# Reordering of weight loading and centring, batch routing, table building and PE warm-up across the engine streams of the fused conv and MoE kernel

A Trainium2 kernel in raw Bass, reviewed for correctness before it was run.

## The reference

~~~python
import numpy as np
import jax
import jax.numpy as jnp
def _softmax(x, axis=-1):
    return jax.nn.softmax(x, axis=axis)
def _gelu(x):
    return jax.nn.gelu(x, approximate=True)
def _silu(x):
    return jax.nn.silu(x)
def _sigmoid(x):
    return jax.nn.sigmoid(x)
def _layernorm(x, axis=-1, eps=1e-05):
    m = jnp.mean(x, axis=axis, keepdims=True)
    v = jnp.var(x, axis=axis, keepdims=True)
    return (x - m) / jnp.sqrt(v + eps)
def _scatter_add(tgt, idx, src, axis=0):
    return tgt.at[idx].add(src)
def _segment_sum(src, seg, n):
    return jax.ops.segment_sum(src, seg, n)
kernel_name = 'mk_metaformer_d1_conv_nhwc512_r4_15d77f'
def setup_inputs(seed: int=0):
    np.random.seed(seed)
    _w = jnp.asarray
    def _rec_inputs():
        import jax
        import jax.numpy as jnp
        _gk = jax.random.key(seed)
        x = -0.000125 + 0.9999 * jax.random.normal(jax.random.fold_in(_gk, 1), (16, 16, 16, 128), jnp.float32)
        return x
    x = _rec_inputs()
    def _L0_conv_setup():
        import jax, jax.numpy as jnp
        import numpy as np
        GROUPS = 8
        STRIDES = (1, 1)
        DILATION = (1, 1)
        key = jax.random.key(seed)
        k1, k2, k3 = jax.random.split(key, 3)
        inputs = jax.random.normal(k1, (16, 16, 16, 128), dtype=jnp.float32)
        kernel = jax.random.normal(k2, (3, 3, 128 // GROUPS, 128), dtype=jnp.float32) * 0.05
        bias = jax.random.normal(k3, (128,), dtype=jnp.float32) * 0.05
        return {'inputs': inputs, 'kernel': kernel, 'bias': bias}
    _L0_conv_all = _L0_conv_setup()
    _L0_conv_in = {k: v for k, v in _L0_conv_all.items() if k in ('kernel', 'bias')}
    del _L0_conv_all
    def _L0_ffn_setup():
        import jax, jax.numpy as jnp
        import numpy as np
        B, S, D, H, E, K = (2, 512, 128, 256, 8, 2)
        def _moe(x, router_w, w_gate, w_up, w_down):
            bsz, seq, d = x.shape
            flat = x.reshape(-1, d)
            logits = flat @ router_w.T
            topk_vals, topk_idx = jax.lax.top_k(logits, K)
            topk_w = jax.nn.softmax(topk_vals, axis=-1)
            s = flat.shape[0]
            dense_w = jnp.zeros((s, E), dtype=flat.dtype).at[jnp.arange(s)[:, None], topk_idx].add(topk_w)
            g = jnp.einsum('sd,edh->esh', flat, w_gate)
            u = jnp.einsum('sd,edh->esh', flat, w_up)
            y = jnp.einsum('esh,ehd->esd', jax.nn.silu(g) * u, w_down)
            out = jnp.einsum('esd,se->sd', y, dense_w)
            return out.reshape(bsz, seq, d)
        key = jax.random.key(seed)
        k1, k2, k3, k4, k5 = jax.random.split(key, 5)
        return {'x': jax.random.normal(k1, (B, S, D), dtype=jnp.float32), 'router_w': jax.random.normal(k2, (E, D), dtype=jnp.float32) * D ** (-0.5), 'w_gate': jax.random.normal(k3, (E, D, H), dtype=jnp.float32) * D ** (-0.5), 'w_up': jax.random.normal(k4, (E, D, H), dtype=jnp.float32) * D ** (-0.5), 'w_down': jax.random.normal(k5, (E, H, D), dtype=jnp.float32) * H ** (-0.5)}
    _L0_ffn_all = _L0_ffn_setup()
    _L0_ffn_in = {k: v for k, v in _L0_ffn_all.items() if k in ('router_w', 'w_gate', 'w_up', 'w_down')}
    del _L0_ffn_all
    return {'x': x, 'L0_conv_kernel': _L0_conv_in['kernel'], 'L0_conv_bias': _L0_conv_in['bias'], 'L0_ffn_router_w': _L0_ffn_in['router_w'], 'L0_ffn_w_gate': _L0_ffn_in['w_gate'], 'L0_ffn_w_up': _L0_ffn_in['w_up'], 'L0_ffn_w_down': _L0_ffn_in['w_down']}
def reference(x, L0_conv_kernel, L0_conv_bias, L0_ffn_router_w, L0_ffn_w_gate, L0_ffn_w_up, L0_ffn_w_down):
    import jax
    import jax.numpy as jnp
    def _L0_conv_ref(inputs, kernel, bias):
        import jax, jax.numpy as jnp
        import numpy as np
        GROUPS = 8
        STRIDES = (1, 1)
        DILATION = (1, 1)
        out = jax.lax.conv_general_dilated(inputs, kernel, window_strides=STRIDES, padding='SAME', rhs_dilation=DILATION, dimension_numbers=('NHWC', 'HWIO', 'NHWC'), feature_group_count=GROUPS)
        out = out + bias
        return jax.nn.relu(out)
    def _L0_ffn_ref(x, router_w, w_gate, w_up, w_down):
        import jax, jax.numpy as jnp
        import numpy as np
        B, S, D, H, E, K = (2, 512, 128, 256, 8, 2)
        def _moe(x, router_w, w_gate, w_up, w_down):
            bsz, seq, d = x.shape
            flat = x.reshape(-1, d)
            logits = flat @ router_w.T
            topk_vals, topk_idx = jax.lax.top_k(logits, K)
            topk_w = jax.nn.softmax(topk_vals, axis=-1)
            s = flat.shape[0]
            dense_w = jnp.zeros((s, E), dtype=flat.dtype).at[jnp.arange(s)[:, None], topk_idx].add(topk_w)
            g = jnp.einsum('sd,edh->esh', flat, w_gate)
            u = jnp.einsum('sd,edh->esh', flat, w_up)
            y = jnp.einsum('esh,ehd->esd', jax.nn.silu(g) * u, w_down)
            out = jnp.einsum('esd,se->sd', y, dense_w)
            return out.reshape(bsz, seq, d)
        return _moe(x, router_w, w_gate, w_up, w_down)
    def _gn(v, G=32, eps=1e-05):
        B_, H_, W_, C_ = v.shape
        g = v.reshape(B_, H_, W_, G, C_ // G)
        m = jnp.mean(g, axis=(1, 2, 4), keepdims=True)
        s = jnp.var(g, axis=(1, 2, 4), keepdims=True)
        return ((g - m) / jnp.sqrt(s + eps)).reshape(v.shape)
    def _ln_c(v, eps=1e-06):
        m = jnp.mean(v, axis=-1, keepdims=True)
        s = jnp.var(v, axis=-1, keepdims=True)
        return (v - m) / jnp.sqrt(s + eps)
    def _ln_t(v, eps=1e-05):
        m = jnp.mean(v, axis=-1, keepdims=True)
        s = jnp.var(v, axis=-1, keepdims=True)
        return (v - m) / jnp.sqrt(s + eps)
    def _to_tokens(v):
        B_, H_, W_, C_ = v.shape
        return v.reshape(B_, H_ * W_, C_)
    def _from_tokens(t, like):
        return t.reshape(like.shape)
    x = x + _L0_conv_ref(_ln_c(x), L0_conv_kernel, L0_conv_bias)
    t = _to_tokens(x)
    t = t + _L0_ffn_ref(_ln_t(t), L0_ffn_router_w, L0_ffn_w_gate, L0_ffn_w_up, L0_ffn_w_down)
    x = _from_tokens(t, x)
    return x
_drawn_inputs = setup_inputs
def setup_inputs(seed=0):
    import zlib
    import numpy as np
    out = dict(_drawn_inputs(seed))
    spreads = {}
    factors = {}
    for name, (base, spread) in spreads.items():
        noise = np.random.default_rng([zlib.crc32(name.encode()), seed]).standard_normal(out[name].shape)
        drawn = base * np.exp(spread * noise) if base else spread * noise
        out[name] = jnp.asarray(drawn.astype(out[name].dtype))
    for name, factor in factors.items():
        out[name] = (out[name] * factor).astype(out[name].dtype)
    return out
~~~

## The kernel before

This version passed the check below.

Parts that the change does not touch are left out, as marked.

~~~python
from contextlib import ExitStack
import numpy as np
import concourse.bass as bass
from concourse import mybir
ALU = mybir.AluOpType
ACT = mybir.ActivationFunctionType
AX = mybir.AxisListType
F32 = mybir.dt.float32
F32R = mybir.dt.float32r
BF16 = mybir.dt.bfloat16
U32 = mybir.dt.uint32
I32 = mybir.dt.int32
P = 128
IMG, HH, WW = 2, 16, 16
PAIRS = HH // 2
N = IMG * HH * WW
TT = N // P
CHUNKS = 8
TOK = CHUNKS * N
E = 8
H = 256
GROUPS = 8
GC = P // GROUPS
CH = 2
HC = P // CH
HG = GROUPS // CH
BANDS = 2 * 3
EPS_CONV, EPS_FFN = 1e-6, 1e-5
BATCHES = [(n, n + 1) for n in range(CHUNKS)]
LAST = len(BATCHES) - 1
EARLY = 4
BATCH_OF = [b for b, (c0, c1) in enumerate(BATCHES) for _ in range(c0, c1)]
BT = TT
CAP = TOK + P
NULL = E * CAP
EARLY_TOK = BATCHES[EARLY][1] * N
T1 = -(-(EARLY_TOK - (E - 1) * (P - 1)) // P)
TILES = (TOK + (E - 1) * (P - 1)) // P
TA = TILES - T1
TILES += (T1 + TA + TILES) % 2
U1, U2, U3 = T1 // 2, (T1 + TA) // 2, (T1 + TA + TILES) // 2
UNITS = U3
X_GROUPS = [(0, 1), (1, 2), (2, 4), (4, 6), (6, 8)]
META = P
RSTD, WA, WB, SLOT_A, SLOT_B, TOKEN = (META + i for i in range(6))
ROW_A = META + 6
ACC = ROW_A
ROW_B = ROW_A + P
WROW = 2 * 2 * H + 2 * P
RING = 8
NOWHERE = 1 << 20
ROUND = 12582912.0
def metaformer_moe(nc, x_rows, x_pairs, conv_k, conv_b, router, gate_up_w, down_w, out):
    zsa = nc.dram_tensor("zsa", [NULL + P, ROW_A], F32, kind="Internal").ap()
    zsb = nc.dram_tensor("zsb", [NULL + P, ROW_B], F32, kind="Internal").ap()
    with ExitStack() as ctx:
        def sb(name, shape, dt=F32):
            return ctx.enter_context(nc.sbuf_tensor(name, shape, dt))
        def sem(name):
            return ctx.enter_context(nc.semaphore(name))
# ... lines 61 to 118 left out
        def bank(name, cols=N):
            return ctx.enter_context(nc.psum_tensor(name, [P, cols], F32))
# ... lines 121 to 126 left out
        ps_gu = [ps_gu0[:], ps_gu1[:]]
        ps_y = [ps_y0[:], ps_y1[:]]
        ps_rw = ps_gu0[:, 0:CH * E]
        ps_table = ps_z[:, 2 * P:N]
        ps_c = [ps_t[0], ps_t[1], ps_h[:], ps_y1[:]] * 2
        ps_route = [(ps_h[:], ps_y1[:])[(b - LAST - 1) % 2] for b in range(len(BATCHES))]
        def logits_of(b):
            cols = (BATCHES[b][1] - BATCHES[b][0]) * TT * E
            return ps_route[b][:, 0:cols].rearrange("p (t e) -> p t e", e=E)
        def ranks_of(b):
            cols = ((BATCHES[b][1] - BATCHES[b][0]) * TT + 1) * 2 * E
            return ps_route[b][:, BT * E:BT * E + cols].rearrange("p (t e) -> p t e", e=2 * E)
        x_loaded = [sem(f"x_loaded{n}") for n in range(CHUNKS)]
        xp_loaded = [sem(f"xp_loaded{n}") for n in range(CHUNKS)]
        ck_loaded, bias_loaded, rw_loaded = sem("ck_loaded"), sem("bias_loaded"), sem("rw_loaded")
        ew_loaded = [sem(f"ew_loaded{e}") for e in range(E)]
        down_loaded = sem("down_loaded")
        ident_zeroed, ident_ready = sem("ident_zeroed"), sem("ident_ready")
        cmat_zeroed, cmat_ready, cmat2_ready = sem("cmat_zeroed"), sem("cmat_ready"), sem("cmat2_ready")
        neghalf_ready, pads_zeroed, consts_ready = sem("neghalf_ready"), sem("pads_zeroed"), sem("consts_ready")
        nulls_zeroed, nulls_ready = sem("nulls_zeroed"), sem("nulls_ready")
        upper_made, upper_ready, tri_made, iod_ready = (
            sem("upper_made"), sem("upper_ready"), sem("tri_made"), sem("iod_ready"))
        ids_ready, negbias_ready = sem("ids_ready"), sem("negbias_ready")
        rwc_ready, rwp_zeroed, rwp_ready = sem("rwc_ready"), sem("rwp_zeroed"), sem("rwp_ready")
        centred, w_hi_ready, w_lo_ready = sem("centred"), sem("w_hi_ready"), sem("w_lo_ready")
        bn1_ready, ve1_ready, rstd1_made, rstd1_ready = (
# ... lines 154 to 177 left out
        banded = "p (q j w) -> p q j w"
        block = ctx.enter_context(nc.Block())
        def through_ring(u):
            return 32 * (u // RING + 1)
        @block.sync
        def _(sp):
            def load_x(n):
                sp.dma_start(xt[:, n * TT:(n + 1) * TT, :], x_rows[n]).then_inc(x_loaded[n], 16)
            def load_xp(n):
                sp.dma_start(xp[:, n].rearrange("p h m -> p (h m)"), x_pairs[n]).then_inc(xp_loaded[n], 16)
            def load_gate_up(e):
                sp.dma_start(ew[:, e], gate_up_w[:, e]).then_inc(ew_loaded[e], 16)
            load_x(0)
            load_x(1)
            sp.dma_start(ckw[:], conv_k).then_inc(ck_loaded, 16)
            load_gate_up(0)
            load_gate_up(1)
            load_xp(0)
            load_x(2)
            load_gate_up(2)
            load_gate_up(3)
            load_x(3)
            load_gate_up(4)
            load_gate_up(5)
            load_xp(1)
            load_gate_up(6)
            load_gate_up(7)
            for n in range(4, CHUNKS):
                load_xp(n - 2)
                load_x(n)
            load_xp(CHUNKS - 2)
            load_xp(CHUNKS - 1)
            sp.dma_start(wall3[:, :, 4 * H:5 * H].bitcast(F32), down_w).then_inc(down_loaded, 16)
            sp.wait_ge(nulls_ready, 1)
            sp.dma_start(zsa[NULL:NULL + P, :], nulls[:, 0:ROW_A]).then_inc(null_tiles, 16)
            sp.dma_start(zsb[0:P, :], nulls[:]).then_inc(null_tiles, 16)
            def load_units(first, last, src, width, tab, row0, need0=None):
                held = 2 * (last - first)
# ... lines 216 to 218 left out
                for u in range(first, last):
                    if need0 is not None:
                        at = need0 + 2 * (u - first) + 1
                        need = sp.value_load(tab[0:1, at:at + 1], min_val=T1, max_val=T1 + TA)
                        sp.wait_ge(landed, need)
                    if u >= RING:
                        sp.wait_ge(stored[u % RING], through_ring(u - RING))
                    for s in range(2):
                        sp.dma_start(zt[:, u % RING, s, 0:width], src[bass.ds(rows[2 * (u - first) + s], P), :]
# ... lines 228 to 233 left out
            for n in range(BATCHES[EARLY][1]):
                sp.wait_ge(scattered[n], 16 * TT)
            sp.wait_ge(table_ready, 1)
            load_set(0, U1, zsa, ROW_A, tab1, T1)
            sp.wait_ge(regions_ready, 1)
            _, ends_at = nc.values_load_multi_w_load_instructions(
                base_i[0:1, :], engines=[mybir.EngineType.SP], min_val=0, max_val=NULL,
                skip_runtime_bounds_check_because="a region's count is at most all the tokens")
            for e in range(E - 1):
                sp.dma_start(zsa[bass.ds(ends_at[e], P), :], nulls[:, 0:ROW_A]).then_inc(a_padded, 16)
            for n in range(BATCHES[EARLY][1], CHUNKS):
                sp.wait_ge(scattered[n], 16 * TT)
            sp.wait_ge(null_tiles, 32)
            sp.wait_ge(a_padded, 16 * (E - 1))
            sp.wait_ge(table_ready, 2)
            load_set(U1, U1 + 4, zsa, ROW_A, tab2, 2 * TILES)
            for e in range(1, E):
                sp.dma_start(zsb[bass.ds(ends_at[E + e], P), :], nulls[:]).then_inc(b_padded, 16)
            load_set(U1 + 4, U2, zsa, ROW_A, tab2, 2 * TILES + 8)
            sp.wait_ge(b_padded, 16 * (E - 1))
            load_set(U2, U3, zsb, ROW_B, tab2, 3 * TILES, 4 * TILES)
            for u in range(UNITS - RING, UNITS):
                sp.wait_ge(stored[u % RING], through_ring(u))
        @block.tensor
        def _(pe):
            def keep_warm(times):
                for _ in range(times):
                    nc.tensor.matmul(ps_y1[:, 0:P], ident[:], ident[:], start=True, stop=True)
            def centre_router():
                pe.wait_ge(cmat2_ready, 1)
                pe.wait_ge(rw_loaded, 16)
                for h in range(CH):
                    last = nc.tensor.matmul(ps_rw[:, h * E:(h + 1) * E], cmat2[:, h].rearrange("p k c -> p (k c)"), rwt[:],
                                            start=True, stop=True)
                last.then_inc(rwc_ready, 1)
            def centre(e):
                pe.wait_ge(ew_loaded[e], 16)
                if e > 3:
                    pe.wait_ge(w_lo_ready, e - 3)
                nc.tensor.matmul(ps_c[e], cmat[:], ew[:, e], start=True, stop=True).then_inc(centred, 1)
            def transpose_x(n):
                pe.wait_ge(xn_ready, n + 1)
# ... lines 276 to 280 left out
                last.then_inc(xnT_ready, 1)
            def conv(n, h, bands=range(BANDS)):
                if bands[0] == 0:
                    if h == 0:
# ... lines 285 to 297 left out
            def rows_and_logits(n):
                b = BATCH_OF[n]
                pe.wait_ge(t_ready, CH * n + 2)
                if n >= 2:
                    pe.wait_ge(t_copied, n - 1)
                else:
                    pe.wait_ge(w_lo_ready, n + 5)
# ... lines 305 to 311 left out
                if n == BATCHES[b][0]:
                    if b < 2:
                        pe.wait_ge(w_lo_ready, 7 + b)
                    else:
                        pe.wait_ge(slots_ready, b - 1)
                at = (n - BATCHES[b][0]) * TT * E
                for i in range(IMG):
# ... lines 319 to 322 left out
                last.then_inc(logits_ready, 1)
            def rank(b):
                held = (BATCHES[b][1] - BATCHES[b][0]) * TT
                pe.wait_ge(mask_ready, b + 1)
# ... lines 327 to 332 left out
                last.then_inc(rank_ready, 1)
            def table(i, entry, cols, tiles):
                pe.wait_ge(entry_ready, i + 1)
                for c in range(cols):
# ... lines 337 to 345 left out
            def transpose_z(u):
                pe.wait_ge(zt_loaded[u % RING], through_ring(u))
                if u >= 1:
                    pe.wait_ge(z_hi_ready, u)
                    pe.wait_ge(z_lo_ready, u)
                for s in range(2):
                    last = nc.tensor.transpose(ps_z[:, s * P:(s + 1) * P], zt[:, u % RING, s, 0:P], ident[:])
                last.then_inc(zT_ready, 1)
            def gate_up(u, s, at):
                if s == 0:
                    pe.wait_ge(z_hi_ready, u + 1)
                    if u >= 2:
                        pe.wait_ge(h_ready, u - 1)
# ... lines 359 to 362 left out
                if s == 1 and u + 1 < UNITS:
                    if u + 1 == U1:
                        pe.wait_ge(table_ready, 2)
                    following.append(expert_of(u + 1, 0))
                nc.tensor.matmul(dst, z_hi[u % 2][:, s, :], lo, start=False, stop=False)
                if s == 1 and u + 1 < UNITS:
                    following.append(expert_of(u + 1, 1))
                if s == 0:
                    pe.wait_ge(z_lo_ready, u + 1)
                nc.tensor.matmul(dst, z_lo[u % 2][:, s, :], hi, start=False, stop=True).then_inc(gu_ready, 1)
                return following
            def transpose_h(u):
# ... lines 375 to 377 left out
                for q in range(4):
                    last = nc.tensor.transpose(ps_h[:, q * P:(q + 1) * P],
                                               hh[u % 2][:, q // 2, q % 2 * P:(q % 2 + 1) * P], ident[:])
                last.then_inc(hps_ready, 1)
            def down(u, at):
                pe.wait_ge(hT_ready, u + 1)
                if u >= 2:
                    pe.wait_ge(y_ready, u - 1)
                for s in range(2):
                    for j in range(2):
                        last = nc.tensor.matmul(ps_y[u % 2][:, s * P:(s + 1) * P], hT[u % 2][:, s, j * P:(j + 1) * P],
                                                wall[:, bass.ds(at[s] + 4 * H + j * P, P)].bitcast(F32),
                                                start=j == 0, stop=j == 1)
                last.then_inc(yps_ready, 1)
            pe.wait_ge(ident_ready, 1)
            keep_warm(12)
            centre_router()
            keep_warm(4)
            centre(0)
            transpose_x(0)
            centre(1)
            pe.wait_ge(ck_loaded, 16)
            pe.wait_ge(rwp_ready, 2)
            for n in range(CHUNKS):
                conv(n, 0)
                if n + 1 < CHUNKS:
                    transpose_x(n + 1)
                if n >= 2:
                    if n == 2:
                        pe.wait_ge(upper_ready, 1)
                        pe.wait_ge(consts_ready, 1)
                    rank(n - 2)
                if n >= 1:
                    rows_and_logits(n - 1)
                if n == 0:
                    centre(2)
                    centre(3)
                if n < CHUNKS - 1:
                    conv(n, 1)
                else:
                    conv(n, 1, range(0, 4))
                    table(0, entry1, 2, T1)
                    conv(n, 1, range(4, BANDS))
                if n == 0:
                    for e in range(4, E):
                        centre(e)
            rows_and_logits(CHUNKS - 1)
            pe.wait_ge(w_lo_ready, E)
            pe.wait_ge(down_loaded, 16)
            pe.wait_ge(table_ready, 1)
            transpose_z(0)
            rank(LAST - 1)
            at = {0: [expert_of(0, 0), expert_of(0, 1)]}
            for u in range(UNITS + 2):
                if u < UNITS:
                    if u == 0:
                        pe.wait_ge(t_ready, CH * CHUNKS)
                    if u == 1:
                        pe.wait_ge(t_copied, CHUNKS)
                    gate_up(u, 0, at[u])
                if u >= 2:
                    if u == 3:
                        pe.wait_ge(slots_ready, LAST + 1)
                    down(u - 2, at[u - 2])
                if u + 1 < UNITS:
                    if u + 1 == U1 - 2:
                        pe.wait_ge(z_hi_ready, u + 1)
                        pe.wait_ge(z_lo_ready, u + 1)
                        table(1, entry2, 5, TILES)
                    transpose_z(u + 1)
                if 1 <= u <= UNITS:
                    if u == 1:
                        pe.wait_ge(slots_ready, LAST)
                    transpose_h(u - 1)
                if u == 1:
                    rank(LAST)
                if u < UNITS:
                    at[u + 1] = gate_up(u, 1, at[u])
        @block.scalar
        def _(act):
            def normalise_x(n):
                group = [i for i, (c0, c1) in enumerate(X_GROUPS) if c0 <= n < c1][0]
                act.wait_ge(rstd1_ready, group + 1)
                if n >= 2:
                    act.wait_ge(xnT_ready, n - 1)
                out4 = xn[n % 2][:].rearrange("p (h b) (k c) -> p h b k c", h=CH, k=2)
                for t in range(TT):
                    i = n * TT + t
                    last = nc.scalar.activation(out4[:, :, t // 2, t % 2, :],
                                                xt[:, i, :].rearrange("p (h c) -> p h c", h=CH),
                                                ACT.Identity, bias=nmr1[:, i:i + 1], scale=rstd1[:, i:i + 1])
# ... lines 469 to 485 left out
            def copy_rows(n):
                act.wait_ge(t_rows_ready, n + 1)
                nc.scalar.copy(zr[:, n * TT:(n + 1) * TT, 0:P], ps_t[n % 2].rearrange("p (t c) -> p t c", c=P)
                               ).then_inc(t_copied, 1)
            def weigh(b):
                c0, c1 = BATCHES[b]
                act.wait_ge(gap_ready, b + 1)
# ... lines 493 to 496 left out
                nc.scalar.activation(zr[:, c0 * TT:c1 * TT, RSTD], rh[:, c0 * TT:c1 * TT], ACT.Copy, scale=2.0
                                     ).then_inc(rstd_written, 1)
            def weight_heads(e):
                act.wait_ge(centred, e + 1)
                nc.scalar.copy(wall3[:, e, 0:2 * H], ps_c[e]).then_inc(w_hi_ready, 1)
# ... lines 502 to 507 left out
            def z_heads(u):
                act.wait_ge(zT_ready, u + 1)
                if u >= 2:
                    act.wait_ge(gu_ready, 2 * u - 2)
                nc.scalar.copy(z_hi[u % 2][:].rearrange("p s c -> p (s c)"), ps_z[:, 0:2 * P]).then_inc(z_hi_ready, 1)
            def silu(u, s):
                act.wait_ge(gu_ready, 2 * u + s + 1)
                if u >= 2 and s == 0:
                    act.wait_ge(h_ready, u - 1)
                nc.scalar.activation(sg[u % 2][:, s, :], ps_gu[u % 2][:, s * N:s * N + H], ACT.Silu,
                                     scale=zt[:, u % RING, s, RSTD:RSTD + 1]).then_inc(sg_ready, 1)
            def h_cols(u):
                act.wait_ge(hps_ready, u + 1)
                if u >= 2:
                    act.wait_ge(yps_ready, u - 1)
                nc.scalar.copy(hT[u % 2][:].rearrange("p s c -> p (s c)"), ps_h[:]).then_inc(hT_ready, 1)
            act.dma_start(bias[:], conv_b).then_inc(bias_loaded, 16)
            act.dma_start(rwt[:], router).then_inc(rw_loaded, 16)
            act.wait_ge(neghalf_ready, 1)
            nc.scalar.activation(th[:], neghalf[:, 0:BT], ACT.Silu)
            normalise_x(0)
            act.wait_ge(pads_zeroed, 2)
            pad_both(0)
            router_blocks()
            normalise_x(1)
            weight_heads(0)
            act.wait_ge(bias_loaded, 16)
            add_bias(0)
            weight_heads(1)
            for n in range(CHUNKS):
                if n >= 2:
                    weigh(n - 2)
                if n + 1 < CHUNKS:
                    pad_both(n + 1)
                if n == 0:
                    weight_heads(2)
                    weight_heads(3)
                if n >= 1:
                    copy_rows(n - 1)
                if n + 2 < CHUNKS:
                    normalise_x(n + 2)
                if n + 1 < CHUNKS:
                    add_bias(n + 1)
                if n == 0:
                    for e in range(4, E):
                        weight_heads(e)
            copy_rows(CHUNKS - 1)
            z_heads(0)
            weigh(LAST - 1)
            for u in range(UNITS + 2):
                if u < UNITS:
                    silu(u, 0)
                if u + 1 < UNITS:
                    z_heads(u + 1)
                if 1 <= u <= UNITS:
                    h_cols(u - 1)
                if u == 1:
                    weigh(LAST)
                if u < UNITS:
                    silu(u, 1)
        @block.vector
        def _(dve):
            def stats_x(n):
                dve.wait_ge(x_loaded[n], 16)
                for t in range(0, TT, 2):
                    i = n * TT + t
                    last = nc.vector.bn_stats(bn1[:, i:i + 2, :].rearrange("p t k -> p (t k)"),
                                              xt[:, i:i + 2, :].rearrange("p t c -> p c t"))
                last.then_inc(bn1_ready, 1)
            def variance_x(group):
                c0, c1 = X_GROUPS[group]
                i = slice(c0 * TT, c1 * TT)
# ... lines 580 to 588 left out
            def pad_odd_of_first():
                rows, par = parities[1]
                dve.wait_ge(xnT_ready, 1)
                nc.vector.tensor_copy(pad[0][rows, :, par:par + PAIRS, 1:1 + WW],
                                      ps_x[0][rows, :].rearrange(banded, q=CH * IMG, j=PAIRS)).then_inc(pad_odd, 1)
            def weight_tails(e):
                dve.wait_ge(w_hi_ready, e + 1)
                nc.vector.tensor_tensor(wall3[:, e, 2 * H:4 * H], ps_c[e], wall3[:, e, 0:2 * H].bitcast(F32),
# ... lines 597 to 603 left out
            def stats_t(n):
                dve.wait_ge(t_copied, n + 1)
                for t in range(0, TT, 2):
                    i = n * TT + t
# ... lines 608 to 628 left out
            def order_pair(b):
# ... lines 630 to 643 left out
                ).then_inc(mask_ready, 1)
            def scale_gap(b):
                c0, c1 = BATCHES[b]
                c = (c1 - c0) * TT
# ... lines 648 to 655 left out
                nc.vector.scalar_tensor_tensor(gap_n[:, 0:c], gap2[:, 0:c], 2.0, rh[:, c0 * TT:c1 * TT],
                                               ALU.mult, ALU.mult).then_inc(gap_ready, 1)
            def slots(b):
                c0, c1 = BATCHES[b]
                c = (c1 - c0) * TT
# ... lines 661 to 669 left out
                if b == LAST:
                    dve.wait_ge(base_ready, LAST + 1)
                    nc.vector.tensor_copy(base_i[:], base[0:1, LAST, :]).then_inc(regions_ready, 1)
                dve.wait_ge(slot_step, 3 * b + 1)
                nc.vector.tensor_tensor(chosen[:, 0:c], mask[:, BT - c:BT, :], place[:, 0:c], ALU.mult
# ... lines 675 to 679 left out
                nc.vector.tensor_copy(zr[:, c0 * TT:c1 * TT, SLOT_A:SLOT_B + 1].bitcast(U32), slot_f[:, 0:c]
                                      ).then_inc(slots_ready, 1)
            def write_weights(b):
                c0, c1 = BATCHES[b]
                i = slice(c0 * TT, c1 * TT)
# ... lines 685 to 687 left out
                nc.vector.scalar_tensor_tensor(zr[:, i, WB], th[:, 0:c], 1.0, rh[:, i], ALU.subtract, ALU.mult,
                                               reverse0=True).then_inc(w_ready, 1)
            def rounding_constants():
                nc.vector.tensor_scalar(floor_c[:], ecap[:, 0, :], 1.0 / P, 127.0 / 256, ALU.mult, ALU.add)
# ... lines 692 to 720 left out
            def early_row():
                dve.wait_ge(table_ps_ready, 1)
                nc.vector.tensor_copy(tab1[:], ps_table[0:1, 0:2 * T1]).then_inc(table_ready, 1)
            def early_used():
                dve.wait_ge(table1_step, 10)
                nc.vector.tensor_tensor(used[:, 0:E], upto[:, 1:E + 1], upto[:, 0:E], ALU.subtract
# ... lines 727 to 731 left out
            def full_counts():
                dve.wait_ge(base_ready, LAST + 1)
                nc.vector.scalar_tensor_tensor(ceil_a[:].rearrange("p k e -> p (k e)"), base[:, LAST, :], 1.0 / P,
                                               ceil_c[:].rearrange("p k e -> p (k e)"), ALU.mult, ALU.subtract
# ... lines 736 to 752 left out
            def full_table():
# ... lines 754 to 773 left out
                nc.vector.tensor_scalar(entry2[:, 2:4], row2[:], float(NULL), None, ALU.min)
                nc.vector.tensor_scalar(entry2[:, 4:5], sum2[:, 4:5], float(T1), None, ALU.add).then_inc(entry_ready, 1)
            def full_row():
                dve.wait_ge(table_ps_ready, 2)
                nc.vector.tensor_copy(tab2[:], ps_table[0:1, 0:5 * TILES]).then_inc(table_ready, 1)
            def z_tails(u):
                dve.wait_ge(z_hi_ready, u + 1)
                if u >= 2:
                    dve.wait_ge(gu_ready, 2 * u - 2)
                nc.vector.tensor_tensor(z_lo[u % 2][:].rearrange("p s c -> p (s c)"), ps_z[:, 0:2 * P],
                                        z_hi[u % 2][:].rearrange("p s c -> p (s c)").bitcast(F32), ALU.subtract
                                        ).then_inc(z_lo_ready, 1)
            def gated(u):
                dve.wait_ge(sg_ready, 2 * u + 2)
                if u >= 2:
                    dve.wait_ge(hps_ready, u - 1)
                nc.vector.tensor_tensor(hh[u % 2][:], ps_gu[u % 2].rearrange("p (s c) -> p s c", s=2)[:, :, H:2 * H],
                                        sg[u % 2][:], ALU.mult).then_inc(h_ready, 1)
            def add_rows(u):
                w, held = (WA, 0) if u < U2 else (WB, ACC)
                dve.wait_ge(yps_ready, u + 1)
# ... lines 795 to 811 left out
            variance_x(0)
            dve.wait_ge(bias_loaded, 16)
            nc.vector.tensor_scalar(negbias[:], bias[:], -1.0, None, ALU.mult).then_inc(negbias_ready, 1)
            stats_x(1)
            variance_x(1)
            shift_x(0)
            dve.wait_ge(upper_made, 2)
            nc.vector.tensor_copy(upper[:], upper_f[:]).then_inc(upper_ready, 1)
            shift_x(1)
            dve.wait_ge(pads_zeroed, 2)
            pad_odd_of_first()
            weight_tails(0)
            stats_x(2)
            weight_tails(1)
            stats_x(3)
            variance_x(2)
            dve.wait_ge(negbias_ready, 1)
            dve.wait_ge(consts_ready, 1)
            dve.wait_ge(iod_ready, 5)
            rounding_constants()
            for n in range(CHUNKS):
                if n == 1:
                    residual(0, 1)
                if n == 2:
                    shift_x(3)
                if n == 3:
                    shift_x(4)
                if 1 <= n <= 2:
                    stats_x(2 * n + 2)
                    stats_x(2 * n + 3)
                    variance_x(n + 2)
                residual(n, 0)
                if n == 0:
                    shift_x(2)
                    for e in range(2, E):
                        weight_tails(e)
                if n >= 2:
                    slots(n - 2)
                    write_weights(n - 2)
                if n == CHUNKS - 1:
                    early_row()
                if n >= 1:
                    stats_t(n - 1)
                    variance_t(n - 1)
                    top_two(n - 1)
                    residual(n, 1)
                    order_pair(n - 1)
                    scale_gap(n - 1)
                if n == CHUNKS - 2:
                    early_table()
            z_tails(0)
            slots(LAST - 1)
            z_tails(1)
            write_weights(LAST - 1)
            stats_t(CHUNKS - 1)
            variance_t(LAST)
            top_two(LAST)
            gated(0)
            order_pair(LAST)
            for u in range(UNITS + 2):
                if u >= 2:
                    add_rows(u - 2)
                if u + 1 == U1 - 2:
                    dve.wait_ge(z_hi_ready, u + 2)
                    full_row()
                if u >= 1 and u + 1 < UNITS:
                    z_tails(u + 1)
                if u == 1:
                    scale_gap(LAST)
                    early_used()
                    slots(LAST)
                if 1 <= u < UNITS:
                    gated(u)
                if u == 1:
                    write_weights(LAST)
                    full_counts()
                if u == 2:
                    full_table()
        @block.gpsimd
        def _(pool):
            last_row = nc.gpsimd.to_reg(NULL - 1)
            last_token = nc.gpsimd.to_reg(TOK - 1)
            def rstd_x(group):
                c0, c1 = X_GROUPS[group]
                i = slice(c0 * TT, c1 * TT)
                pool.wait_ge(ve1_ready, group + 1)
                nc.gpsimd.tensor_tensor(rstd1[:, i], ve1[:, i], neghalf[:, 0:(c1 - c0) * TT], ALU.pow
                                        ).then_inc(rstd1_made, 1)
            def half_rstd_t(b):
                c0, c1 = BATCHES[b]
                i = slice(c0 * TT, c1 * TT)
                pool.wait_ge(ve2_ready, b + 1)
                nc.gpsimd.tensor_tensor(rh[:, i], ve2[:, i], neghalf[:, 0:(c1 - c0) * TT], ALU.pow
                                        ).then_inc(rh_ready, 1)
            def dispatch(n, first, last):
                if first == 0:
                    pool.wait_ge(slots_ready, n + 1)
                    pool.wait_ge(w_ready, n + 1)
                    pool.wait_ge(rstd_written, n + 1)
                    pool.wait_ge(t_copied, n + 1)
                for i in range(n * TT + first, n * TT + last):
                    nc.gpsimd.indirect_dma_start(
                        zsa, bass.IndirectOffsetOnAxis(zr[:, i, SLOT_A:SLOT_A + 1].bitcast(U32), 0),
                        zr[:, i, :], None, bounds_check=last_row, oob_is_err=False
                    ).then_inc(scattered[n], 16)
            def pass_on(u):
                pool.wait_ge(y_ready, u + 1)
                for s in range(2):
                    row = zt[:, u % RING, s]
                    nc.gpsimd.indirect_dma_start(
                        zsb, bass.IndirectOffsetOnAxis(row[:, SLOT_B:SLOT_B + 1].bitcast(U32), 0),
                        row, None, bounds_check=last_row, oob_is_err=False
                    ).then_inc(stored[u % RING], 16)
            def report_landed(u):
                pool.wait_ge(stored[u % RING], through_ring(u))
                nc.gpsimd.sem_inc(landed, 2)
            def put_out(u):
                pool.wait_ge(y_ready, u + 1)
                for s in range(2):
                    row = zt[:, u % RING, s]
# ... lines 932 to 934 left out
                    ).then_inc(stored[u % RING], 16)
            nc.gpsimd.memset(ident[:], 0.0).then_inc(ident_zeroed, 1)
            nc.gpsimd.memset(neghalf[:], -0.5).then_inc(neghalf_ready, 1)
            pool.wait_ge(ident_zeroed, 1)
            nc.gpsimd.affine_select(out=ident[:], in_=ident[:], compare_op=ALU.not_equal, fill=1.0, base=0,
                                    pattern=[[-1, P]], channel_multiplier=1).then_inc(ident_ready, 1)
            nc.gpsimd.memset(cmat[:], -1.0 / P).then_inc(cmat_zeroed, 1)
            pool.wait_ge(cmat_zeroed, 1)
            nc.gpsimd.affine_select(out=cmat[:], in_=cmat[:], compare_op=ALU.not_equal, fill=1.0 - 1.0 / P, base=0,
                                    pattern=[[-1, P]], channel_multiplier=1).then_inc(cmat_ready, 1)
            pool.wait_ge(neghalf_ready, 1)
            nc.gpsimd.memset(warm[:], 4.0).then_inc(neghalf_ready, 1)
            pool.wait_ge(neghalf_ready, 2)
            nc.gpsimd.tensor_tensor(warm[:], warm[:], neghalf[:], ALU.pow)
            rstd_x(0)
            nc.gpsimd.memset(upper_f[:], 1.0).then_inc(upper_made, 1)
            nc.gpsimd.memset(tri[:], 1.0).then_inc(tri_made, 1)
            pool.wait_ge(upper_made, 1)
            nc.gpsimd.affine_select(out=upper_f[:], in_=upper_f[:], compare_op=ALU.is_gt, fill=0.0, base=0,
                                    pattern=[[1, P]], channel_multiplier=-1).then_inc(upper_made, 1)
            rstd_x(1)
            pool.wait_ge(tri_made, 1)
            nc.gpsimd.affine_select(out=tri[:], in_=tri[:], compare_op=ALU.is_ge, fill=0.0, base=0,
                                    pattern=[[1, E], [-1, E]], channel_multiplier=0).then_inc(iod_ready, 1)
            nc.gpsimd.iota(iod[:], pattern=[[0, BT], [1, E]], base=0, channel_multiplier=0,
                           allow_small_or_imprecise_dtypes=True).then_inc(iod_ready, 1)
            nc.gpsimd.iota(ecap[:], pattern=[[0, 2], [CAP, E]], base=0, channel_multiplier=0,
                           allow_small_or_imprecise_dtypes=True).then_inc(iod_ready, 1)
            nc.gpsimd.iota(tile_id[:], pattern=[[0, 1]], base=0, channel_multiplier=1,
                           allow_small_or_imprecise_dtypes=True).then_inc(iod_ready, 1)
            nc.gpsimd.iota(tile_row[:], pattern=[[0, 1]], base=0, channel_multiplier=P,
                           allow_small_or_imprecise_dtypes=True).then_inc(iod_ready, 1)
            rstd_x(2)
            nc.gpsimd.iota(zr[:, :, TOKEN].bitcast(I32), pattern=[[P, CHUNKS * TT]], base=0, channel_multiplier=1
                           ).then_inc(ids_ready, 1)
            nc.gpsimd.memset(nulls[:], 0.0).then_inc(nulls_zeroed, 1)
            pool.wait_ge(nulls_zeroed, 1)
            nc.gpsimd.memset(nulls[:, SLOT_A:TOKEN + 1].bitcast(U32), NOWHERE).then_inc(nulls_ready, 1)
            pool.wait_ge(ids_ready, 1)
            rstd_x(3)
            half_rstd_t(0)
# ... lines 976 to 990 left out
def kernel(x, L0_conv_kernel, L0_conv_bias, L0_ffn_router_w, L0_ffn_w_gate, L0_ffn_w_up, L0_ffn_w_down):
# ... lines 992 to 1004 left out
    arrays = {
# ... lines 1006 to 1008 left out
        "conv_b": np.tile(np.asarray(L0_conv_bias).reshape(CH, HC).T, (2, 1)),
# ... lines 1010 to 1015 left out
    args = [nc.dram_tensor(k, a.shape, mybir.dt.from_np(a.dtype), kind="ExternalInput").ap()
            for k, a in arrays.items()]
    out = nc.dram_tensor("out", [TOK, P], F32, kind="ExternalOutput").ap()
# ... lines 1019 to 1022 left out
~~~

## The change

The change shortens the start and the handover from convolution to experts. The convolution weights load in two halves with their own semaphores, and the first expert weights arrive and are centred and split earlier. Idle PE time is filled with warm-up matmuls into unused banks. The last batch's routing and the second table are moved between expert units so that units 0 to 2 start sooner, and waits in `dispatch` that later signals already imply are dropped.

~~~diff
--- before.py
+++ after.py
@@ -39,8 +39,9 @@
 TA = TILES - T1
 TILES += (T1 + TA + TILES) % 2
 U1, U2, U3 = T1 // 2, (T1 + TA) // 2, (T1 + TA + TILES) // 2
 UNITS = U3
+TABLE_UNIT = U1 - 3
 X_GROUPS = [(0, 1), (1, 2), (2, 4), (4, 6), (6, 8)]
 META = P
 RSTD, WA, WB, SLOT_A, SLOT_B, TOKEN = (META + i for i in range(6))
 ROW_A = META + 6
@@ -137,9 +138,10 @@
             cols = ((BATCHES[b][1] - BATCHES[b][0]) * TT + 1) * 2 * E
             return ps_route[b][:, BT * E:BT * E + cols].rearrange("p (t e) -> p t e", e=2 * E)
         x_loaded = [sem(f"x_loaded{n}") for n in range(CHUNKS)]
         xp_loaded = [sem(f"xp_loaded{n}") for n in range(CHUNKS)]
-        ck_loaded, bias_loaded, rw_loaded = sem("ck_loaded"), sem("bias_loaded"), sem("rw_loaded")
+        ck_loaded = [sem(f"ck_loaded{h}") for h in range(CH)]
+        bias_loaded, rw_loaded = sem("bias_loaded"), sem("rw_loaded")
         ew_loaded = [sem(f"ew_loaded{e}") for e in range(E)]
         down_loaded = sem("down_loaded")
         ident_zeroed, ident_ready = sem("ident_zeroed"), sem("ident_ready")
         cmat_zeroed, cmat_ready, cmat2_ready = sem("cmat_zeroed"), sem("cmat_ready"), sem("cmat2_ready")
@@ -186,20 +188,24 @@
             def load_xp(n):
                 sp.dma_start(xp[:, n].rearrange("p h m -> p (h m)"), x_pairs[n]).then_inc(xp_loaded[n], 16)
             def load_gate_up(e):
                 sp.dma_start(ew[:, e], gate_up_w[:, e]).then_inc(ew_loaded[e], 16)
+            def load_conv(h):
+                sp.dma_start(ckw[:, h * BANDS:(h + 1) * BANDS, :], conv_k[:, h * BANDS:(h + 1) * BANDS, :]
+                             ).then_inc(ck_loaded[h], 16)
             load_x(0)
-            load_x(1)
-            sp.dma_start(ckw[:], conv_k).then_inc(ck_loaded, 16)
             load_gate_up(0)
             load_gate_up(1)
+            load_x(1)
+            load_conv(0)
+            load_gate_up(2)
             load_xp(0)
+            load_conv(1)
+            load_gate_up(3)
             load_x(2)
-            load_gate_up(2)
-            load_gate_up(3)
-            load_x(3)
             load_gate_up(4)
             load_gate_up(5)
+            load_x(3)
             load_xp(1)
             load_gate_up(6)
             load_gate_up(7)
             for n in range(4, CHUNKS):
@@ -255,11 +261,11 @@
             for u in range(UNITS - RING, UNITS):
                 sp.wait_ge(stored[u % RING], through_ring(u))
         @block.tensor
         def _(pe):
-            def keep_warm(times):
+            def keep_warm(bank, times):
                 for _ in range(times):
-                    nc.tensor.matmul(ps_y1[:, 0:P], ident[:], ident[:], start=True, stop=True)
+                    nc.tensor.matmul(bank[:, 0:P], ident[:], ident[:], start=True, stop=True)
             def centre_router():
                 pe.wait_ge(cmat2_ready, 1)
                 pe.wait_ge(rw_loaded, 16)
                 for h in range(CH):
@@ -389,15 +395,16 @@
                                                 wall[:, bass.ds(at[s] + 4 * H + j * P, P)].bitcast(F32),
                                                 start=j == 0, stop=j == 1)
                 last.then_inc(yps_ready, 1)
             pe.wait_ge(ident_ready, 1)
-            keep_warm(12)
+            keep_warm(ps_y1, 5)
             centre_router()
-            keep_warm(4)
             centre(0)
+            centre(1)
+            keep_warm(ps_y1, 4)
             transpose_x(0)
-            centre(1)
-            pe.wait_ge(ck_loaded, 16)
+            centre(2)
+            pe.wait_ge(ck_loaded[0], 16)
             pe.wait_ge(rwp_ready, 2)
             for n in range(CHUNKS):
                 conv(n, 0)
                 if n + 1 < CHUNKS:
@@ -409,51 +416,57 @@
                     rank(n - 2)
                 if n >= 1:
                     rows_and_logits(n - 1)
                 if n == 0:
-                    centre(2)
                     centre(3)
+                    pe.wait_ge(ck_loaded[1], 16)
                 if n < CHUNKS - 1:
                     conv(n, 1)
                 else:
-                    conv(n, 1, range(0, 4))
+                    conv(n, 1, range(0, 2))
                     table(0, entry1, 2, T1)
-                    conv(n, 1, range(4, BANDS))
+                    conv(n, 1, range(2, BANDS))
                 if n == 0:
                     for e in range(4, E):
                         centre(e)
+            keep_warm(ps_y0, 2)
             rows_and_logits(CHUNKS - 1)
+            rank(LAST - 1)
             pe.wait_ge(w_lo_ready, E)
             pe.wait_ge(down_loaded, 16)
             pe.wait_ge(table_ready, 1)
             transpose_z(0)
-            rank(LAST - 1)
+            keep_warm(ps_y0, 4)
             at = {0: [expert_of(0, 0), expert_of(0, 1)]}
             for u in range(UNITS + 2):
                 if u < UNITS:
                     if u == 0:
                         pe.wait_ge(t_ready, CH * CHUNKS)
                     if u == 1:
                         pe.wait_ge(t_copied, CHUNKS)
                     gate_up(u, 0, at[u])
+                if u == UNITS - 1:
+                    gate_up(u, 1, at[u])
                 if u >= 2:
                     if u == 3:
                         pe.wait_ge(slots_ready, LAST + 1)
                     down(u - 2, at[u - 2])
                 if u + 1 < UNITS:
-                    if u + 1 == U1 - 2:
-                        pe.wait_ge(z_hi_ready, u + 1)
-                        pe.wait_ge(z_lo_ready, u + 1)
-                        table(1, entry2, 5, TILES)
+                    if u == TABLE_UNIT + 1:
+                        pe.wait_ge(table_ready, 2)
                     transpose_z(u + 1)
+                if u == 2:
+                    rank(LAST)
                 if 1 <= u <= UNITS:
                     if u == 1:
                         pe.wait_ge(slots_ready, LAST)
                     transpose_h(u - 1)
-                if u == 1:
-                    rank(LAST)
-                if u < UNITS:
+                if u < UNITS - 1:
                     at[u + 1] = gate_up(u, 1, at[u])
+                if u == TABLE_UNIT:
+                    pe.wait_ge(z_hi_ready, u + 2)
+                    pe.wait_ge(z_lo_ready, u + 2)
+                    table(1, entry2, 5, TILES)
         @block.scalar
         def _(act):
             def normalise_x(n):
                 group = [i for i, (c0, c1) in enumerate(X_GROUPS) if c0 <= n < c1][0]
@@ -525,16 +538,17 @@
             act.dma_start(rwt[:], router).then_inc(rw_loaded, 16)
             act.wait_ge(neghalf_ready, 1)
             nc.scalar.activation(th[:], neghalf[:, 0:BT], ACT.Silu)
             normalise_x(0)
+            weight_heads(0)
             act.wait_ge(pads_zeroed, 2)
             pad_both(0)
             router_blocks()
+            weight_heads(1)
             normalise_x(1)
-            weight_heads(0)
+            weight_heads(2)
             act.wait_ge(bias_loaded, 16)
             add_bias(0)
-            weight_heads(1)
             for n in range(CHUNKS):
                 if n >= 2:
                     weigh(n - 2)
                 if n + 1 < CHUNKS:
@@ -550,22 +564,22 @@
                     add_bias(n + 1)
                 if n == 0:
                     for e in range(4, E):
                         weight_heads(e)
+            weigh(LAST - 1)
             copy_rows(CHUNKS - 1)
             z_heads(0)
-            weigh(LAST - 1)
             for u in range(UNITS + 2):
                 if u < UNITS:
                     silu(u, 0)
                 if u + 1 < UNITS:
                     z_heads(u + 1)
                 if 1 <= u <= UNITS:
                     h_cols(u - 1)
+                if u < UNITS:
+                    silu(u, 1)
                 if u == 1:
                     weigh(LAST)
-                if u < UNITS:
-                    silu(u, 1)
         @block.vector
         def _(dve):
             def stats_x(n):
                 dve.wait_ge(x_loaded[n], 16)
@@ -820,10 +834,11 @@
             shift_x(1)
             dve.wait_ge(pads_zeroed, 2)
             pad_odd_of_first()
             weight_tails(0)
+            weight_tails(1)
             stats_x(2)
-            weight_tails(1)
+            weight_tails(2)
             stats_x(3)
             variance_x(2)
             dve.wait_ge(negbias_ready, 1)
             dve.wait_ge(consts_ready, 1)
@@ -842,9 +857,9 @@
                     variance_x(n + 2)
                 residual(n, 0)
                 if n == 0:
                     shift_x(2)
-                    for e in range(2, E):
+                    for e in range(3, E):
                         weight_tails(e)
                 if n >= 2:
                     slots(n - 2)
                     write_weights(n - 2)
@@ -858,35 +873,35 @@
                     order_pair(n - 1)
                     scale_gap(n - 1)
                 if n == CHUNKS - 2:
                     early_table()
+            slots(LAST - 1)
             z_tails(0)
-            slots(LAST - 1)
-            z_tails(1)
             write_weights(LAST - 1)
             stats_t(CHUNKS - 1)
             variance_t(LAST)
+            z_tails(1)
+            gated(0)
             top_two(LAST)
-            gated(0)
             order_pair(LAST)
-            for u in range(UNITS + 2):
-                if u >= 2:
-                    add_rows(u - 2)
-                if u + 1 == U1 - 2:
-                    dve.wait_ge(z_hi_ready, u + 2)
+            z_tails(2)
+            scale_gap(LAST)
+            early_used()
+            gated(1)
+            for u in range(2, UNITS + 2):
+                if u == TABLE_UNIT + 1:
                     full_row()
-                if u >= 1 and u + 1 < UNITS:
+                add_rows(u - 2)
+                if u + 1 < UNITS:
                     z_tails(u + 1)
-                if u == 1:
-                    scale_gap(LAST)
-                    early_used()
+                if u == 2:
                     slots(LAST)
-                if 1 <= u < UNITS:
+                    write_weights(LAST)
+                if u < UNITS:
                     gated(u)
-                if u == 1:
-                    write_weights(LAST)
+                if u == 2:
                     full_counts()
-                if u == 2:
+                if u == 3:
                     full_table()
         @block.gpsimd
         def _(pool):
             last_row = nc.gpsimd.to_reg(NULL - 1)
@@ -904,12 +919,10 @@
                 nc.gpsimd.tensor_tensor(rh[:, i], ve2[:, i], neghalf[:, 0:(c1 - c0) * TT], ALU.pow
                                         ).then_inc(rh_ready, 1)
             def dispatch(n, first, last):
                 if first == 0:
-                    pool.wait_ge(slots_ready, n + 1)
                     pool.wait_ge(w_ready, n + 1)
                     pool.wait_ge(rstd_written, n + 1)
-                    pool.wait_ge(t_copied, n + 1)
                 for i in range(n * TT + first, n * TT + last):
                     nc.gpsimd.indirect_dma_start(
                         zsa, bass.IndirectOffsetOnAxis(zr[:, i, SLOT_A:SLOT_A + 1].bitcast(U32), 0),
                         zr[:, i, :], None, bounds_check=last_row, oob_is_err=False
~~~

## The check

The check is the build for the chip, then a run in the instruction-level simulator with its race detector on. The run must end, and the outputs must be finite and agree with the reference within bounds. The ways it can end:

A. it passes
B. a data race: two accesses to the same memory (SBUF, PSUM or DRAM) that nothing orders, a PSUM bank conflict among them
C. a semaphore race: a wait that different increments can meet, or an increment or clear that is not ordered with a wait and can change what the wait sees
D. deadlock or hang: instructions wait on each other for ever, whether the build finds the cycle, the simulator stops, or the run times out
E. NaN or inf turns up in an output or on the way
F. wrong values: finite, but they differ from the reference by more than the check allows
G. a read of memory that was never written or still holds another tile's data, or an access out of bounds
H. the build refuses the kernel: no space, an operand or instruction that the hardware rules do not allow, or a check of the builder such as low-precision accumulation
I. the chip stops the program with an error

## The review, before the run

The constants are T1=14, TA=24, TILES=38, U1=7, U2=19, UNITS=38 and TABLE_UNIT=4.

**Weight split (`w_hi_ready`), the least trusted place.** The pre-loop ACT code now calls `weight_heads(0)`, `weight_heads(1)` and `weight_heads(2)`. The loop's `if n == 0:` block lies between two hunks. Hunk one leaves an offset of 14 lines, and hunk two starts at 550/564, also 14, so nothing between them was deleted. That block still holds `weight_heads(2)` and `weight_heads(3)`. PE dropped `centre(2)` from its loop and DVE moved to `range(3, E)`, but ACT did not follow.

ACT therefore increments `w_hi_ready` 3+2+4 = 9 times, in the order 0, 1, 2, 2, 3, 4, 5, 6, 7. DVE still waits `dve.wait_ge(w_hi_ready, e + 1)`.

- The second `weight_heads(2)` passes `centred >= 3` at once. It rewrites `wall3[:, 2, 0:2 * H]` and rereads `ps_c[2]`, which is `ps_h`. DVE's `weight_tails(2)` needs only `w_hi_ready >= 3`, and it reads that same SBUF range and bank.
- Before the second copy, ACT waits for `xp_loaded[0]` and, in `pad_both(1)`, presumably `xnT_ready` 2. PE reaches that through `conv(0, 0)`, which depends on DVE no further than `pad_odd_of_first`. That precedes `weight_tails(2)`, so neither side is ordered after the other.
- `weight_tails(3)` waits for 4, which the duplicate supplies. Its reads of `wall3[:, 3, 0:2 * H]` and `ps_y1` are not ordered after `weight_heads(3)`. Tails 4 to 7 are likewise released one copy early and could read unwritten `wall3`.
- `centre(6)` overwrites `ps_h` after `w_lo_ready` 3, with no order against the duplicate's read.

An early conflict is the duplicate copy against `weight_tails(2)`. All increments come from ACT in order, so each count is met by a fixed instruction; this is not a semaphore race. Nothing blocks, because there are too many increments rather than too few.

**Other places checked.**
- `ck_loaded`: `conv(0,0)` waits for half 0 and `conv(0,1)` for half 1. This is safe if the hidden indexing of `ckw` is h-major, as the slices suggest.
- Warm-ups: `ps_y1` has no reader before `centre(3)`. `ps_y0` appears to alias a transpose bank whose last reader precedes `conv(7)`. All the writes are on PE.
- `dispatch` without `slots_ready` and `t_copied`: `write_weights(n)` follows `slots(n)` on DVE, and `weigh(n)` follows `copy_rows(n)` on ACT, for n=6 and 7 too. `w_ready` and `rstd_written` therefore cover the dropped waits.
- `weigh`/`scale_gap` buffers: `scale_gap(7)` still follows `write_weights(6)`, so `th` and `gap_n` keep their order.
- `mask`: `order_pair(7)` follows `slots(6)`, which follows `rank(6)`.
- `ps_h`: `transpose_h(0)` waits `slots_ready` 7. `ps_y1`: `down(1)` at u=3 waits `slots_ready` 8, after `rank(7)` at u=2.
- Table two: PE writes after `z_hi_ready` and `z_lo_ready` reach 6. DVE's `full_row` runs at u=5, and PE waits `table_ready` 2 before `transpose_z(6)`. 190 columns fit in 256, and no other engine is in the bank.
- DVE pre-loop: `z_tails(2)` and `gated(1)` need PE trip 1 and ACT u=1, which need only `z_tails(1)` and `gated(0)`. `rank(7)` needs `order_pair(7)`, which is earlier on DVE. There is no cycle.
- Units 0 to 6 load before `dispatch(7)` is needed, so its later place cannot block them.
- Last unit: `gate_up(37, 1)` runs once, early. Its bank was freed by `h_ready` 36, and `gu_ready` still totals 76.

The unordered pair arises in chunk 0, before any of the reordered routing. With the race detector on, it should be reported before an early tail spreads NaN.

Chances: A 2%, B 87%, C 2%, D 1%, E 2%, F 1%, G 4%, H 1%, I 0%.
Forecast: B.

## The result

The version read memory that it had not written, or went out of bounds.

~~~text
RuntimeError: Attempt to read data for sbuf tensor wall (id: 26) accessed memory that's uninitialized
~~~

## The repair

A later version passed the same check. Against the failing version:

~~~diff
--- before.py
+++ after.py
@@ -548,19 +548,18 @@
             weight_heads(2)
             act.wait_ge(bias_loaded, 16)
             add_bias(0)
             for n in range(CHUNKS):
                 if n >= 2:
                     weigh(n - 2)
                 if n + 1 < CHUNKS:
                     pad_both(n + 1)
                 if n == 0:
-                    weight_heads(2)
                     weight_heads(3)
                 if n >= 1:
                     copy_rows(n - 1)
                 if n + 2 < CHUNKS:
                     normalise_x(n + 2)
                 if n + 1 < CHUNKS:
                     add_bias(n + 1)
                 if n == 0:
                     for e in range(4, E):
~~~

## Why

**The fault.** `weight_heads(2)` was added ahead of ACT's chunk loop, after `normalise_x(1)`, but the old call inside the loop's first `if n == 0:` block stayed. PE's counterpart `centre(2)` was moved, and DVE's loop became `for e in range(3, E):`. ACT alone ran the expert-2 step twice.

Each call ends its copy of the high part with `.then_inc(w_hi_ready, 1)`. ACT's order of heads is therefore 0, 1, 2, 2, 3, 4, 5, 6, 7: nine increments for eight experts. The wait in `weight_tails(e)` names an expert only by a count:

`dve.wait_ge(w_hi_ready, e + 1)`

| count reached | made by | releases |
|---|---|---|
| 3 | heads(2) | tails(2), correct |
| 4 | heads(2) again | tails(3), one early |
| 5 | heads(3) | tails(4), one early |
| 6, 7, 8 | heads(4), (5), (6) | tails(5), (6), (7), one early |

The released instruction reads `wall3[:, e, 0:2 * H].bitcast(F32)`. In the code shown, only `weight_heads(e)` writes that range. The down-projection load fills `4 * H:5 * H`, and the tail itself writes `2 * H:4 * H`.

At count 4 the duplicate has just finished and `weight_heads(3)` is only the next ACT step, so the range of expert 3 has not been written. If DVE arrives late enough to be right for expert 3, expert 4 has a wider window. Between `weight_heads(3)` and `weight_heads(4)` ACT runs `normalise_x(2)` and `add_bias(1)`, and `centre(4)` follows `conv(0, 1)` on PE. DVE runs tails 3 to 7 back to back. One of these reads meeting unwritten bytes fits the tool's message: "Attempt to read data for sbuf tensor wall (id: 26) accessed memory that's uninitialized". The line that makes `wall3` a view of `wall` is among those left out; the names and the shared layout fit.

**The repair.** It deletes one line, the `weight_heads(2)` inside the loop. The order of heads becomes 0 to 7, once each, so the increment numbered e + 1 again comes from `weight_heads(e)`. Every tail is then ordered behind its own head. This cures the ordering and does not merely quiet the check. The second write of expert 2's high part and the second read of `ps_c[2]` go with it, so the pair that no line shown orders against `weight_tails(2)` is gone too.

The repair touches nothing else. The split `ck_loaded`, the new load order, the warm-up banks, the move of table two and `rank(LAST)`, the early `gate_up` of the last unit and the two waits dropped from `dispatch` all remain in the version that passed. With the second call gone, they pass the check.

**Not settled.** The message names no instruction, so it does not tell which of tails 3 to 7 read first. Nor does the evidence show why the duplicate's pair with `weight_tails(2)`, which no line shown orders, was not reported before the unwritten read.

## On a chip

By the code, a tail released early would compute the low part from whatever bytes `wall3` held before, and the late head would then pair a correct high part with that wrong low part, giving silently wrong weights whenever the timing falls that way. In addition `weight_tails(3)` and `weight_heads(3)` could read `ps_c[3]` at the same time, and the Trainium skill's "PSUM — Partial Sum Buffer" page says two engines on one bank and quadrant raise a collision error, reads against reads included. No chip run is shown.

## The review in hindsight

The review found the cause. It compared the offsets of the two ACT hunks, concluded that the loop's `weight_heads(2)` was still there, counted nine increments and saw that tails 4 to 7 "could read unwritten `wall3`". The repair removes exactly that call. It nevertheless chose B and gave G 4%.

The step that went wrong is the last one: "With the race detector on, it should be reported before an early tail spreads NaN." Two things were assumed there. One is that an unordered pair earlier in the program is also the first to be reported. The other is that an early tail's unwritten read would show itself through a spreading NaN, when the tool refuses the read itself.

For expert 3 the review said only that the reads "are not ordered after `weight_heads(3)`". Asking who had written that range so far would have gone further. When the duplicate brings the count to 4, no instruction shown has written `wall3[:, 3, 0:2 * H]`, and `weight_heads(3)` is still to come on ACT. By contrast, the duplicate against `weight_tails(2)` touches bytes that were already written, and copies the same `ps_c[2]` again as long as `centre(6)` has not replaced it. That contrast made G a serious rival to B.

## What to carry to other kernels

When a step is moved ahead of a loop on several engines, list the calls of each engine in order and check that each index occurs exactly once everywhere. One call left behind on the producer adds an increment, and every later wait on that count is met one item too early. An extra increment does not itself hold up a `wait_ge`, so besides the repeated step's own accesses look for the harm at the consumer: for each early wait, ask whether the bytes it reads have been written at all, because a first read of unwritten memory can end the run even where the same repeated step appears to leave a data race.
